# A change to a kernel

A Trainium2 kernel in Tile. Each change is traced through the code before it is run; then its result is given, and at the end why.

## The inputs

The reference program's inputs, by name, type and shape:

~~~text
x: float32 [4096, 512]
adj: float32 [4096, 4096]
L0_gnn_Wq: float32 [512, 512]
L0_gnn_bq: float32 [512]
L0_gnn_Wk: float32 [512, 512]
L0_gnn_bk: float32 [512]
L0_gnn_Wv: float32 [512, 512]
L0_gnn_bv: float32 [512]
L1_gnn_W1: float32 [512, 128]
L1_gnn_b1: float32 [128]
L1_gnn_W2: float32 [128, 512]
L1_gnn_b2: float32 [512]
~~~

## The kernel

This version passes the check below.

~~~python
import math
from collections import defaultdict
from contextlib import ExitStack
import concourse.bass as bass
import concourse.tile as tile
from concourse import mybir
from concourse.bass import ts
from concourse.masks import make_identity
from concourse._compat import with_exitstack
F32 = mybir.dt.float32
AF = mybir.ActivationFunctionType
ALU = mybir.AluOpType
AX = mybir.AxisListType
PSUM = bass.MemoryType.PSUM
DRAM = bass.MemoryType.DRAM
P = 128
W = 512
CW = 1024
@with_exitstack
def tile_graph_attention_then_gcn(
    ctx: ExitStack,
    tc: tile.TileContext,
    x: bass.AP,
    xT: bass.AP,
    adj: bass.AP,
    adjT: bass.AP,
    wqT: bass.AP,
    wkT: bass.AP,
    wvT: bass.AP,
    bq: bass.AP,
    bk: bass.AP,
    bv: bass.AP,
    w1: bass.AP,
    b1: bass.AP,
    w2: bass.AP,
    b2: bass.AP,
    out: bass.AP,
):
    nc = tc.nc
    N, D = x.shape
    H = w1.shape[1]
    NT = N // P
    ND = D // P
    NG = N // W
    NP = NT // 2
    HW = W // 2
    NCK = N // CW
    PER = W // P
    HALF_SCALE = 0.5 / math.sqrt(D)
    EPS = 1e-5
    ctx.enter_context(tc.manual_schedule())
    const = ctx.enter_context(tc.tile_pool(name="const", bufs=1))
    dram = ctx.enter_context(tc.tile_pool(name="dram", bufs=1, space=DRAM))
    psum = ctx.enter_context(tc.tile_pool(name="psum", bufs=2, space=PSUM))
    ident = const.tile([P, P], F32, name="ident")
    ones = const.tile([P, P], F32, name="ones")
    half_t = const.tile([P, 1], F32, name="half_t")
    bq_t = const.tile([P, ND], F32, name="bq_t")
    bk_t = const.tile([P, ND], F32, name="bk_t")
    b1_t = const.tile([P, 2], F32, name="b1_t")
    t_sb = const.tile([P, NT, H], F32, name="t_sb")
    c_sb = const.tile([P, NT], F32, name="c_sb")
    c0_t = const.tile([P, 1], F32, name="c0_t")
    ub_t = const.tile([P, ND], F32, name="ub_t")
    u_d = [dram.tile([P, 7, 2, HW], F32, name=f"u_d{g}") for g in range(NG)]
    s_d = {
        (k, d): dram.tile([P, 2, 2, P], F32, name=f"s_d{k}_{d}")
        for k in range(4)
        for d in range(NG)
    }
    BLOCKS = ((0, 2), (2, 4), (4, 8), (8, 12), (12, 16))
    xs_d = {a: dram.tile([P, 4, b - a, 2 * P], F32, name=f"xs_d{a}") for a, b in BLOCKS}
    x1_d = [dram.tile([P, 2, D], F32, name=f"x1_d{i}") for i in range(NT // 2)]
    utp = ctx.enter_context(tc.tile_pool(name="utp", bufs=8, side="right"))
    att = ctx.enter_context(ExitStack())
    sap = att.enter_context(tc.tile_pool(name="sap", bufs=8, side="right"))
    accp = att.enter_context(tc.tile_pool(name="accp", bufs=1, side="right"))
    bcp = att.enter_context(tc.tile_pool(name="bcp", bufs=1, side="right"))
    small = att.enter_context(tc.tile_pool(name="small", bufs=4, side="right"))
    xnp = att.enter_context(tc.tile_pool(name="xnp", bufs=3, side="right"))
    form = ExitStack()
    mp = form.enter_context(tc.tile_pool(name="mp", bufs=1, side="right"))
    m_t = mp.tile([P, ND, D], F32, name="m_t")
    g_t = mp.tile([P, D], F32, name="g_t")
    xtp = form.enter_context(tc.tile_pool(name="xtp", bufs=2, side="right"))
    uop = form.enter_context(tc.tile_pool(name="uop", bufs=1, side="right"))
    def bank(tag, name, bufs=1):
        return psum.tile([P, W], F32, tag=tag, name=name, bufs=bufs)
    m_tags = ["m0", "m1"]
    def mbank(name):
        m_tags.append(m_tags.pop(0))
        return bank(m_tags[-1], name)
    S1, S2, S3, S4, A11, A12, A22 = range(7)
    B11, B21, B22, T1, T2, T3, T4 = range(7)
    B12 = T4
    OPERANDS = {1: (A11, B11), 2: (A12, B21), 3: (S4, B22), 4: (A22, T4), 5: (S1, T1),
                6: (S2, T2), 7: (S3, T3)}
    ORDER = (1, 2, 6, 7, 5, 4, 3)
    UT, UO, XTS, SA, S, XN, CB, MB, MACC, LACC, O, OT, RL, XR, T = ({} for _ in range(15))
    def load_xts(b):
        XTS[b] = xtp.tile([P, ND, W], F32, tag="xt", name=f"xt{b}")
        nc.sync.dma_start(XTS[b], xT[:, ts(b, W)].rearrange("(c p) i -> p c i", p=P))
    def u_products(b):
        ps = {}
        def one(o, c):
            def go():
                if c == 0:
                    ps[o] = bank("o", f"psu{b}_{o}", 4)
                nc.tensor.matmul(
                    ps[o], m_t[:, c, ts(o, P)], XTS[b][:, c, :], start=c == 0, stop=c == ND - 1
                )
                if c == ND - 1:
                    if o == 0:
                        if b:
                            UO[b] = uop.tile([P, 7, 2, HW], F32, tag="ut", name=f"uo{b}")
                        else:
                            for k in ORDER:
                                new_operand(0, k)
                    pair = (B11, B12) if o < 2 else (B21, B22)
                    if b:
                        to = UO[b][:, pair[0] : pair[1] + 1 : pair[1] - pair[0], o % 2, :]
                        todo = [(to, ps[o].rearrange("p (h i) -> p h i", h=2))]
                    else:
                        todo = [
                            (UT[0, pair[h]][:, o % 2, :], ps[o][:, ts(h, HW)]) for h in range(2)
                        ]
                    for to, src in todo:
                        nc.scalar.activation(
                            to, src, AF.Identity, bias=ub_t[:, o : o + 1], scale=HALF_SCALE
                        )
                    if o == ND - 1:
                        if b:
                            combine_u(nc.gpsimd, {k: UO[b][:, k] for k in range(7)})
                            nc.gpsimd.dma_start(u_d[b], UO[b])
                        else:
                            combine_u(nc.vector, {k: UT[0, k] for k in range(7)})
            return go
        return [one(o, c) for o in range(ND) for c in range(ND)]
    def combine_u(eng, ut):
        for out_, a, b_ in ((T1, B12, B11), (T2, B22, T1), (T3, B22, B12), (T4, B21, T2)):
            eng.tensor_tensor(ut[out_], ut[a], ut[b_], ALU.subtract)
    def new_operand(g, k):
        b = OPERANDS[k][1]
        UT[g, b] = utp.tile([P, 2, HW], F32, tag="ut", name=f"ut{g}_{b}")
        return b
    def load_operand(g, k):
        b = new_operand(g, k)
        nc.sync.dma_start(UT[g, b], u_d[g][:, b])
    PLAIN = {A11: (0, 0), A12: (2, 0), A22: (2, 1)}
    def plain(d, a):
        c, t = PLAIN[a]
        return XTS[d].rearrange("p c (t a j) -> p c t a j", t=2, j=P)[:, c : c + 2, t]
    def form_s(d):
        a11, a12, a22 = (plain(d, a) for a in (A11, A12, A22))
        a21 = XTS[d].rearrange("p c (t a j) -> p c t a j", t=2, j=P)[:, 0:2, 1]
        for a in (A11, A12, A22):
            SA[0, d, a] = plain(d, a)
        for a in (S1, S2, S3, S4):
            SA[0, d, a] = sap.tile([P, 2, 2, P], F32, tag="sa", name=f"sa0_{d}_{a}")
        s1, s2, s3, s4 = (SA[0, d, a] for a in (S1, S2, S3, S4))
        tt = nc.vector.tensor_tensor
        return [
            lambda: tt(s1, a21, a22, ALU.add),
            lambda: tt(s2, s1, a11, ALU.subtract),
            lambda: tt(s3, a11, a21, ALU.subtract),
            lambda: tt(s4, a12, s2, ALU.subtract),
        ]
    def store_s(d):
        for a in (S1, S2, S3, S4):
            nc.sync.dma_start(s_d[a, d], SA[0, d, a])
    def load_s(g, d, k):
        a = OPERANDS[k][0]
        SA[g, d, a] = sap.tile([P, 2, 2, P], F32, tag="sa", name=f"sa{g}_{d}_{a}")
        if a in PLAIN:
            c, t = PLAIN[a]
            src = xT[c * P : (c + 2) * P, d * W + t * 2 * P : d * W + (t + 1) * 2 * P]
            nc.sync.dma_start(
                SA[g, d, a].rearrange("p c a j -> p c (a j)"),
                src.rearrange("(c p) i -> p c i", p=P),
            )
        else:
            nc.sync.dma_start(SA[g, d, a], s_d[a, d])
    def sum_x(q):
        w = t_sb[:, ts(q % 3, 8), :].rearrange("p (a b) c -> p a (b c)", a=4)
        a11, a21, a12, a22 = (w[:, k] for k in range(4))
        nc.sync.dma_start(
            w.rearrange("p (t a) c -> p t (a c)", t=2),
            x[ts(q // 2, W), :].rearrange("(t j p) d -> j p t d", p=P, t=2)[q % 2],
        )
        def row_part(r):
            if q >= PER // 2:
                row_parts(q // 2 * PER + q % 2 + 2 * r, w[:, 2 * r : 2 * r + 2].rearrange("p a d -> p (a d)"))
        def add():
            tt = nc.gpsimd.tensor_tensor
            tt(a22, a21, a22, ALU.add)
            tt(a21, a21, a11, ALU.subtract)
            tt(a11, a22, a11, ALU.subtract)
            tt(a12, a12, a11, ALU.subtract)
        def store():
            a = max(a for a, _ in BLOCKS if a <= q)
            nc.gpsimd.dma_start(xs_d[a][:, :, q - a, :], w)
        T["sum_x", q] = row_part, add, store
    def begin_scores(g, d):
        S[g, d] = adjp.tile([P, 2, 2, W], F32, tag="adj", name=f"s{g}_{d}")
        s = S[g, d].rearrange("p t j i -> p (t j) i")
        nc.scalar.copy(s, CB[g].unsqueeze(1).to_broadcast([P, 4, W]))
    def add_scores(g, d):
        s = S[g, d].rearrange("p t j i -> p (t j) i")
        nc.gpsimd.dma_start(
            s,
            adjT[ts(d, 4 * P), ts(g, W)].rearrange("(t p) i -> p t i", p=P),
            accum_op=ALU.add,
        )
    def pair(g, q):
        return S[g, q // 2][:, :, q % 2]
    def spread(col, name):
        dg = sap.tile([P, PER, P], F32, tag="sa", name=f"diag{name}")
        nc.vector.tensor_tensor(
            dg,
            ident.unsqueeze(1).to_broadcast([P, PER, P]),
            col.unsqueeze(2).to_broadcast([P, PER, P]),
            ALU.mult,
        )
        T["diag", name] = dg
    def in_every_row(name, into):
        dg = T.pop(("diag", name))
        ps = mbank(f"bc{name}")
        nc.tensor.matmul(ps, ones, dg.rearrange("p r i -> p (r i)"), start=True, stop=True)
        nc.scalar.copy(into, ps)
    def load_rows(g):
        XR[g] = rowp.tile([P, PER, D], F32, tag="xr", name=f"xr{g}")
        nc.sync.dma_start(XR[g], x[ts(g, W), :].rearrange("(r p) d -> p r d", p=P))
    def row_parts(i, xr):
        product = t_sb[:, 24 : 24 + PER, :].rearrange("p a b -> p (a b)")
        nc.vector.scalar_tensor_tensor(
            product, xr, 1.0, g_t, ALU.mult, ALU.mult, accum_out=c_sb[:, i : i + 1]
        )
    def add_c0(g):
        c = c_sb[:, ts(g, PER)]
        nc.vector.tensor_scalar(c, c, c0_t, None, ALU.add)
        spread(c, f"c{g}")
    def row_consts(g):
        CB[g] = bcp.tile([P, W], F32, tag="cb", name=f"cb{g}")
        in_every_row(f"c{g}", CB[g])
    def qk(g, d, k, j):
        if k == 1 and j == 0:
            T["X"] = bank("x", f"X{g}_{d}")
        if k in (2, 7) and j == 0:
            T["Y"] = bank("y", f"Y{g}_{d}_{k}")
        a, b = OPERANDS[k]
        for c in range(2):
            nc.tensor.matmul(
                T["X" if k in (1, 6, 5, 3) else "Y"][:, ts(j, HW)],
                SA[g, d, a][:, c, j, :],
                UT[g, b][:, c, :],
                start=k in (1, 2, 7) and j == 0 and c == 0,
                stop=c == 1,
                skip_group_check=True,
            )
    def qk_read(g, d, k):
        ps = T["X" if k in (1, 6, 5, 3) else "Y"].rearrange("p (j i) -> p j i", j=2)
        h, i = {1: (0, 0), 2: (0, 0), 6: (1, 0), 7: (1, 1), 5: (1, 1), 4: (1, 0), 3: (0, 1)}[k]
        ck = S[g, d][:, h, :, ts(i, HW)]
        nc.vector.tensor_tensor(ck, ps, ck, ALU.add)
    def new_max(g, q, h):
        ck = pair(g, q)
        if q == 0:
            if h == 0:
                MACC[g] = accp.tile([P, W], F32, tag="macc", name=f"macc{g}")
                nc.vector.tensor_tensor(MACC[g], ck[:, 0, :], ck[:, 1, :], ALU.max)
        else:
            nc.vector.tensor_tensor(MACC[g], MACC[g], ck[:, h, :], ALU.max)
    def turn(acc, name):
        ps = mbank(name)
        for r in range(PER):
            nc.tensor.transpose(ps[:, ts(r, P)], acc[:, ts(r, P)], ident)
        return ps.rearrange("p (r j) -> p r j", j=P)
    def turn_max(g):
        ps = turn(MACC[g], f"mt{g}")
        m = small.tile([P, PER], F32, tag="m", name=f"m{g}")
        nc.vector.tensor_reduce(m, ps, AX.X, ALU.max)
        spread(m, f"m{g}")
    def spread_max(g):
        MB[g] = bcp.tile([P, W], F32, tag="mb", name=f"mb{g}")
        in_every_row(f"m{g}", MB[g])
    def shift(g, q, h):
        ck = pair(g, q)[:, h, :]
        nc.vector.tensor_tensor(ck, ck, MB[g], ALU.subtract)
    def exps(g, q):
        ck = pair(g, q)
        nc.scalar.activation(ck, ck, AF.Exp, scale=2.0)
    def sums(g, q):
        ck = pair(g, q)
        if q == 0:
            LACC[g] = accp.tile([P, W], F32, tag="lacc", name=f"lacc{g}")
            nc.gpsimd.tensor_tensor(LACC[g], ck[:, 0, :], ck[:, 1, :], ALU.add)
        else:
            for h in range(2):
                nc.gpsimd.tensor_tensor(LACC[g], LACC[g], ck[:, h, :], ALU.add)
    PHASES = [(g, a, b, k) for g in range(NG) for a, b in BLOCKS for k in ORDER]
    def load_x(n):
        g, a, b, k = PHASES[n]
        pool = xnp2 if n % 4 == 3 else xnp
        XN[n] = pool.tile([P, b - a, 2 * P], F32, tag="xn", name=f"xn{n}")
        plain = {1: (0, 0), 2: (1, 0), 4: (1, 1)}
        if k in plain:
            t, f = plain[k]
            src = x.rearrange("(d t j p) f -> t p d j f", p=P, t=2, j=2)[t]
            for d in range(a // 2, b // 2):
                nc.sync.dma_start(
                    XN[n][:, 2 * d - a : 2 * d - a + 2], src[:, d, :, ts(f, 2 * P)]
                )
        else:
            nc.sync.dma_start(XN[n], xs_d[a][:, {6: 0, 7: 1, 3: 2, 5: 3}[k]])
    def quarters(g, q):
        ck = pair(g, q)
        return ck[:, 0, :HW], ck[:, 0, HW:], ck[:, 1, :HW], ck[:, 1, HW:]
    def px_t2(g, q):
        b11, b12, _, b22 = quarters(g, q)
        nc.gpsimd.tensor_tensor(b12, b12, b11, ALU.subtract)
        nc.gpsimd.tensor_tensor(b12, b22, b12, ALU.subtract)
    def px_t34(g, q):
        b = pair(g, q)[:, :, :HW]
        t2 = pair(g, q)[:, 0, HW:].unsqueeze(1).to_broadcast([P, 2, HW])
        nc.vector.tensor_tensor(b, b, t2, ALU.subtract)
    def px_t1(g, q):
        _, t2, _, b22 = quarters(g, q)
        nc.vector.tensor_tensor(t2, b22, t2, ALU.subtract)
    px_reads = []
    def px_read(g, first, k):
        letter = "PX" if k in (1, 6, 5, 3) else "PY"
        ps = T[letter].rearrange("p (f i) -> p f i", f=2)
        f, i = {1: (0, 0), 2: (0, 0), 6: (1, 0), 7: (1, 1), 5: (1, 1), 4: (1, 0), 3: (0, 1)}[k]
        to = OT[g][:, 2 * f : 2 * f + 2, ts(i, HW)]
        def go():
            if first and k in (1, 6, 7, 3):
                nc.scalar.copy(to, ps)
            else:
                nc.vector.tensor_tensor(to, ps, to, ALU.add)
        px_reads.append((letter, go))
    def read_px(letters=("PX", "PY")):
        for one in list(px_reads):
            if one[0] in letters:
                px_reads.remove(one)
                one[1]()
    PX_US = 0.43
    def px_items(g):
        def one(n, q, f):
            _, a, b, k = PHASES[n]
            def go():
                if q == a and f == 0:
                    if n + 3 < len(PHASES):
                        load_x(n + 3)
                    if k in (6, 5, 3, 4):
                        read_px(("PY",) if k == 4 else ("PX",))
                    if k == 1 and a == 0:
                        OT[g] = rowp.tile([P, ND, W], F32, tag="ot", name=f"ot{g}")
                    if k in (1, 2, 7):
                        T["PX" if k == 1 else "PY"] = bank("o", f"p{n}", 4)
                begins = k in (1, 2, 7) and q == a
                nc.tensor.matmul(
                    T["PX" if k in (1, 6, 5, 3) else "PY"][:, ts(f, HW)],
                    XN[n][:, q - a, ts(f, P)],
                    quarters(g, q)[{1: 0, 2: 2, 6: 1, 7: 0, 5: 1, 4: 2, 3: 3}[k]],
                    start=begins and f == 0,
                    stop=q == b - 1,
                    skip_group_check=True,
                )
                if f == 1:
                    if k == 6:
                        px_t34(g, q)
                    if k == 7:
                        px_t1(g, q)
                    if q == b - 1:
                        px_read(g, a == 0, k)
            return PX_US, go
        return [
            one(n, q, f)
            for n, (g_, a, b, k) in enumerate(PHASES)
            if g_ == g
            for q in range(a, b)
            for f in range(2)
        ]
    def row_sums(g):
        ps = turn(LACC[g], f"l{g}")
        l = small.tile([P, PER], F32, tag="l", name=f"l{g}")
        nc.vector.tensor_reduce(l, ps, AX.X, ALU.add)
        RL[g] = small.tile([P, PER], F32, tag="rl", name=f"rl{g}")
        nc.vector.reciprocal(RL[g], l)
    def add_bv(g):
        xr = XR[g]
        for r in range(PER):
            nc.gpsimd.tensor_tensor(xr[:, r, :], xr[:, r, :], bv_t, ALU.add)
    def norm_stats(pool, r):
        stats = pool.tile([P, nc.vector.BN_STATS_DIM], F32, tag="stats", name="stats")
        nc.vector.bn_stats(stats, r)
        mv = pool.tile([P, nc.vector.BN_AGGR_DIM], F32, tag="mv", name="mv")
        nc.vector.bn_aggr(mv, stats)
        rstd = pool.tile([P, 1], F32, tag="rstd", name="rstd")
        nc.gpsimd.tensor_scalar(rstd, mv[:, 1:2], EPS, None, ALU.add)
        nc.gpsimd.tensor_tensor(rstd, rstd, half_t, ALU.pow)
        shift = pool.tile([P, 1], F32, tag="shift", name="shift")
        nc.gpsimd.tensor_scalar(shift, mv[:, 0:1], rstd, -1.0, ALU.mult, ALU.mult)
        return shift, rstd
    def norm_apply(r, shift, rstd):
        nc.scalar.activation(r, r, AF.Identity, bias=shift, scale=rstd)
    def layer_norm(pool, r):
        norm_apply(r, *norm_stats(pool, r))
    def rows_out(g, r, c):
        if c == 0 and r == 0:
            read_px()
        if c == 0:
            T["ro"] = mbank(f"x1_{g}_{r}")
        ps = T["ro"]
        nc.tensor.matmul(
            ps, OT[g][:, c, ts(r, P)], wv_t[:, c, :], start=c == 0, stop=c == ND - 1
        )
        if c == ND - 1:
            xr = XR[g][:, r, :]
            nc.vector.scalar_tensor_tensor(xr, ps, RL[g][:, r : r + 1], xr, ALU.mult, ALU.add)
            T["norm", g, r] = norm_stats(small, xr)
    def rows_norm(g, r):
        norm_apply(XR[g][:, r, :], *T.pop(("norm", g, r)))
    def add_b2(g, r):
        xb = sap.tile([P, D], F32, tag="sa", name=f"xb{g}_{r}")
        nc.gpsimd.tensor_tensor(xb, XR[g][:, r, :], b2_t, ALU.add)
        i = g * PER + r
        nc.gpsimd.dma_start(x1_d[i // 2][:, i % 2], xb)
    def project(g, r):
        ps = mbank(f"x1ps{g}_{r}")
        for c in range(ND):
            nc.tensor.transpose(ps[:, ts(c, P)], XR[g][:, r, ts(c, P)], ident)
        x1t = rowp.tile([P, ND, P], F32, tag="x1t", name=f"x1t{g}_{r}")
        nc.scalar.copy(x1t.rearrange("p c i -> p (c i)"), ps)
        T["x1t", g, r] = x1t
    def project2(g, r):
        x1t = T.pop(("x1t", g, r))
        ps = mbank(f"tps{g}_{r}")
        for c in range(ND):
            nc.tensor.matmul(
                ps[:, :H], x1t[:, c, :], w1_t[:, c, :], start=c == 0, stop=c == ND - 1
            )
        nc.vector.tensor_copy(t_sb[:, g * PER + r, :], ps[:, :H])
    def row_items(g, between):
        def item(us, f, *args):
            return us, lambda: f(*args)
        def out(r):
            return [item(0.86, rows_out, g, r, c) for c in range(ND)]
        def norm(r):
            return [item(0, rows_norm, g, r), item(0, add_b2, g, r)]
        def pro(r):
            return [item(0.44, project, g, r)]
        def pro2(r):
            return [item(0.9, project2, g, r)]
        w = between
        return [
            *out(0), *out(1), *norm(0), *out(2), *norm(1), *out(3), *norm(2), *w(2), *pro(0),
            *norm(3), *w(2), *pro(1), *w(2), *pro2(0), *w(2), *pro(2), *w(2), *pro2(1), *w(2),
            *pro(3), *w(2), *pro2(2), *w(4), *pro2(3),
        ]
    with tc.tile_pool(name="wqk", bufs=1) as wp:
        wk_t = wp.tile([P, ND, D], F32, name="wk_t")
        wq_t = wp.tile([P, ND, D], F32, name="wq_t")
        wk_n = wp.tile([P, ND, D], F32, name="wk_n")
        wq_n = wp.tile([P, ND, D], F32, name="wq_n")
        bq_r = wp.tile([P, W], F32, name="bq_r")
        bk_r = wp.tile([P, W], F32, name="bk_r")
        g_c = wp.tile([P, ND], F32, name="g_c")
        nc.scalar.dma_start(bk_t, bk)
        nc.scalar.dma_start(bq_t, bq)
        for w_t, wT in ((wq_t, wqT), (wk_t, wkT)):
            for o in range(2):
                nc.sync.dma_start(
                    w_t[:, :, ts(o, D // 2)],
                    wT.rearrange("(c p) o -> p c o", p=P)[:, :, ts(o, D // 2)],
                )
        make_identity(nc, ident)
        nc.gpsimd.memset(ones, 1.0)
        nc.gpsimd.memset(half_t, -0.5)
        load_xts(0)
        rows0 = t_sb[:, : PER * PER, :].rearrange("p (r a) b -> p r (a b)", r=PER)
        nc.sync.dma_start(rows0, x[:W, :].rearrange("(r p) d -> p r d", p=P))
        load_xts(1)
        for i in range(4):
            nc.gpsimd.dma_start(
                b1_t[ts(i // 2, H // 2), i % 2 : i % 2 + 1], b1[ts(i % 2, H // 2), :]
            )
        def evict(n, out_, in_):
            if n % 2:
                nc.vector.tensor_copy(out_, in_)
            else:
                nc.scalar.copy(out_, in_)
        def times(w_t, b_r, into):
            product = t_sb[:, 24 : 24 + PER, :].rearrange("p a b -> p (a b)")
            for c in range(into.shape[1]):
                nc.vector.scalar_tensor_tensor(
                    product,
                    w_t[:, c, :],
                    HALF_SCALE,
                    b_r,
                    ALU.mult,
                    ALU.mult,
                    accum_out=into[:, c : c + 1],
                )
        for name, b_t, b_r in (("bk", bk_t, bk_r), ("bq", bq_t, bq_r)):
            spread(b_t, name)
            in_every_row(name, b_r)
        for w_t, w_n in ((wq_t, wq_n), (wk_t, wk_n)):
            for o in range(ND):
                ps = bank("o", f"psw{o}", 4)
                for c in range(ND):
                    nc.tensor.transpose(ps[:, ts(c, P)], w_t[:, c, ts(o, P)], ident)
                evict(o, w_n[:, o, :], ps)
        times(wq_t, bk_r, g_c)
        spread(g_c, "g")
        times(wk_t, bq_r, ub_t)
        for a in range(ND):
            ps = bank("o", f"psm{a}", 4)
            for o in range(ND):
                nc.tensor.matmul(
                    ps, wq_n[:, o, ts(a, P)], wk_n[:, o, :], start=o == 0, stop=o == ND - 1
                )
            evict(a, m_t[:, a, :], ps)
            if a == 1:
                in_every_row("g", g_t)
                times(bq_r.unsqueeze(1), bk_r, c0_t)
                for r in range(PER):
                    row_parts(r, rows0[:, r, :])
                add_c0(0)
    SLOTS = 12
    adjp = ctx.enter_context(tc.tile_pool(name="adjp", bufs=SLOTS))
    first = u_products(0)
    for f in first[:ND]:
        f()
    row_consts(0)
    begin_scores(0, 0)
    add_scores(0, 0)
    for f in form_s(0):
        f()
    for f in first[ND:]:
        f()
    hooks = defaultdict(list)
    def at(unit, n, f, *args):
        n += unit * len(ORDER)
        hooks[n // len(ORDER), n % len(ORDER)].append(lambda: f(*args))
    def run(unit, n):
        for f in hooks.pop((unit, n), ()):
            f()
    work = {}
    work[0] = 11, [(0.86, f) for g in range(1, 6) for f in u_products(g)]
    work[11] = 7, [(0.86, f) for g in range(6, NG) for f in u_products(g)]
    for g in range(2, NG):
        at(max((g - 1) * ND * ND // 7 - 1, 0), 0, load_xts, g)
    formed = {}
    for d in range(NG):
        if d:
            at(2 * d - 2, 4, lambda d: formed.update({d: form_s(d)}), d)
            for n in range(4):
                at(2 * d - 2, 4 + 3 * n, lambda d, n: formed[d][n](), d, n)
        at(2 * d, 1, store_s, d)
    for q in range(NP):
        at(max(q - 1, 0), 0, sum_x, q)
        for r in range(2):
            at(q, 3 + 2 * r, lambda q, r: T["sum_x", q][0](r), q, r)
        at(q, 6, lambda q: T["sum_x", q][1](), q)
        at(q + 1, 2, lambda q: T["sum_x", q][2](), q)
    HH = H // 2
    ST = {}
    def left(src, a, q):
        t, h = {A11: (0, 0), A12: (1, 0), A22: (1, 1)}[a]
        return src[:, 2 * q + t, ts(h, HH)]
    def sums_of(src, into, half, qa, qb):
        if qa == half:
            for a in (S1, S2, S3, S4):
                into[a, half] = utp.tile([P, 2, HW], F32, tag="ut", name=f"st{len(into)}")
        v = src.rearrange("p (q t) (g h) -> p t g q h", t=2, g=2)[:, :, :, qa:qb]
        a11, a21, a12, a22 = (v[:, t, h] for t in range(2) for h in range(2))
        s1, s2, s3, s4 = (
            into[a, half].rearrange("p c (q h) -> p (c q) h", h=HH)[:, qa - half : qb - half]
            for a in (S1, S2, S3, S4)
        )
        tt = nc.gpsimd.tensor_tensor
        tt(s1, a21, a22, ALU.add)
        tt(s2, s1, a11, ALU.subtract)
        tt(s3, a11, a21, ALU.subtract)
        tt(s4, a12, s2, ALU.subtract)
    def sum_t(half, qa, qb):
        sums_of(t_sb, ST, half, qa, qb)
    ORDER1 = (1, 2, 6, 5, 7, 4, 3)
    BANKS = {1: "x", 2: "y", 6: "o", 5: "o", 7: "o", 4: "o", 3: "m0"}
    loads = []
    UNITS = []
    parts = []
    blocks = [(0, 0, 512), (0, 2048, 512), (1, 0, 512), (1, 2048, 256)]
    for n, (_, i0, w) in enumerate(blocks):
        pairs = 512 // w
        for q in range(0, NP, pairs):
            UNITS.append((n, q, pairs))
            for s in range(2):
                if pairs == 1:
                    loads.append((2 * q * P, 2, i0 + s * 2 * w, 2 * w))
                else:
                    loads.append((2 * (q + s) * P, 2, i0, 4 * w))
    i0 = 2048 + 1024
    for cols in (W, W // 2, W // 2):
        parts.append((i0, cols, len(loads)))
        per = 2048 // cols
        loads += [(j * P, per, i0, cols) for j in range(0, NT, per)]
        i0 += cols
    assert i0 == N
    CK, TT, BK = {}, {}, {}
    def load_to(u):
        while len(CK) < min(2 * u + 2, len(loads)):
            j, tiles, i, cols = loads[len(CK)]
            ck = adjp.tile([P, tiles, cols], F32, tag="adj", name=f"ck{len(CK)}")
            nc.sync.dma_start(
                ck, adjT[j : j + tiles * P, i : i + cols].rearrange("(t p) i -> p t i", p=P)
            )
            CK[len(CK)] = ck
    def right(u, i, half, b):
        pairs = UNITS[u][2]
        w = 512 // pairs
        m, s = (2 * u + half, 0) if pairs == 1 else (2 * u + i, half)
        if b in (T1, T3, T2):
            return TT[m][:, (T1, T3, T2).index(b), ts(s, w)]
        t, h = {B11: (0, 0), T4: (0, 1), B21: (1, 0), B22: (1, 1)}[b]
        return CK[m].rearrange("p t (s h w) -> p t s h w", h=2, w=w)[:, t, s, h]
    def b_side(u):
        def views(m):
            w = 512 // UNITS[u][2]
            v = CK[m].rearrange("p t (s h w) -> p t h s w", h=2, w=w)
            return v, TT[m].rearrange("p k (s w) -> p k s w", w=w)
        def t13(m):
            TT[m] = adjp.tile([P, 3, W], F32, tag="adj", name=f"tt{m}")
            v, t = views(m)
            nc.vector.tensor_tensor(t[:, :2], v[:, :, 1], v[:, 0], ALU.subtract)
        def t2(m):
            v, t = views(m)
            nc.vector.tensor_tensor(t[:, 2], v[:, 1, 1], t[:, 0], ALU.subtract)
        def t4(m):
            v, t = views(m)
            nc.vector.tensor_tensor(v[:, 0, 1], v[:, 1, 0], t[:, 2], ALU.subtract)
        return [lambda f=f, m=m: f(m) for f in (t13, t2, t4) for m in (2 * u, 2 * u + 1)]
    def open_block(n):
        w = blocks[n][2]
        BK[n] = {
            k: bank(BANKS[k], f"b{n}_{k}", 4 if BANKS[k] == "o" else 1)[:, :w] for k in (1, 2)
        }
    def product(u, k):
        n, q0, pairs = UNITS[u]
        if k not in BK[n]:
            w = blocks[n][2]
            BK[n][k] = bank(BANKS[k], f"b{n}_{k}", 4 if BANKS[k] == "o" else 1)[:, :w]
        src, sums = (h_sb, SH) if blocks[n][0] else (t_sb, ST)
        a, b = OPERANDS[k]
        for i in range(pairs):
            q = q0 + i
            if a in (A11, A12, A22):
                lhs = left(src, a, q)
            else:
                lhs = sums[a, q // 8 * 8].rearrange("p c (q h) -> p (c q) h", h=HH)[:, q % 8]
            for half in range(2):
                nc.tensor.matmul(
                    BK[n][k][ts(half, HH)],
                    lhs,
                    right(u, i, half, b),
                    start=q == 0,
                    stop=q == NP - 1,
                )
    def strassen(n, beside, done=()):
        w = blocks[n][2]
        mine = [u for u, (b, _, _) in enumerate(UNITS) if b == n]
        if n not in BK:
            open_block(n)
        def post(k):
            add = lambda to, a: nc.vector.tensor_tensor(to, BK[n][k], a, ALU.add)
            if k == 1:
                C[n] = [
                    pools[1].tile([P, 2 * w], F32, tag=c, name=f"{c}{n}", padded_shape=[P, 2 * W])
                    for c in ("cl", "ch")
                ]
            c11, c12, c21, c22 = (c[:, ts(i, w)] for c in C[n] for i in range(2))
            if k == 1:
                nc.scalar.copy(c21, BK[n][k])
            elif k == 2:
                add(c11, c21)
            elif k == 6:
                add(c21, c21)
            elif k == 5:
                add(c12, c21)
            elif k == 7:
                add(c22, c12)
                add(c21, c21)
            elif k == 4:
                add(c21, c21)
            else:
                add(c12, c12)
        for u in mine:
            load_to(u + 2)
            ahead = b_side(u + 1) if u + 1 < len(UNITS) else []
            for s, k in enumerate(ORDER1):
                if s < len(ahead):
                    ahead[s]()
                for f in beside.pop(7 * (u - mine[0]) + s, ()):
                    f()
                if (u, k) not in done:
                    product(u, k)
                if u == mine[-1]:
                    post(k)
        assert not beside
    C, SH, pools = {}, {}, []
    spare = [(u, k) for u in range(3) for k in (1, 2)]
    EARLY, MID, LATE = (1, 2, 4), (2, 4, 6), (3, 5, 6)
    PREP = [
        (1, LATE), (2, EARLY), (2, LATE), (3, MID), (4, EARLY), (4, LATE), (5, EARLY), (5, LATE),
        (6, MID), (7, MID), (8, EARLY), (8, LATE), (9, MID), (10, MID), (11, MID), (12, MID),
    ]
    for n in range(NG * NG * len(ORDER)):
        (g, d), k = divmod(n // len(ORDER), NG), ORDER[n % len(ORDER)]
        if g:
            unit, place = divmod(2 * (n - 5), len(ORDER))
            at(unit, place, load_s, g, d, k)
    for g in range(NG):
        s0 = g * NP
        s1 = s0 + NP
        if g:
            for n, k in enumerate(ORDER):
                at(s0 - 2 + (2 * n + 1) // 7, (2 * n + 1) % 7, load_operand, g, k)
            at(s0 - 2, 1, add_c0, g)
            at(s0 - 2, 3, row_consts, g)
        for q in range(NP):
            d, j = divmod(q, 2)
            if (g or d) and j == 0:
                at(s0 + q - 2, 4, begin_scores, g, d)
                at(s0 + q - 2, 5, add_scores, g, d)
            for h in range(2):
                n = 1 + 3 * (2 * j + h) if d < NP // 2 - 1 else 2 * j + h
                at(s0 + 2 * d + 2 + n // 7, n % 7, new_max, g, q, h)
            unit, (n0, n1, n2) = PREP[q]
            at(s1 + unit, n0, shift, g, q, 0)
            at(s1 + unit, n1, shift, g, q, 1)
            at(s1 + unit, n1, exps, g, q)
            at(s1 + unit, n2, sums, g, q)
            at(s1 + unit, n2, px_t2, g, q)
        at(s1, 5, turn_max, g)
        at(s1 + 1, 1, spread_max, g)
        if g < NG - 1:
            at(s1 + 13, 4, row_sums, g)
        at(s1 + 14, 0, load_rows, g)
        at(s1 + 15, 0, add_bv, g)
        px = px_items(g)
        if g == NG - 1:
            for n, (u, k) in enumerate(spare):
                px.insert((8, 14, 20, 26, 90, 150)[n], (0.86, lambda u=u, k=k: product(u, k)))
        if g:
            px.reverse()
            by = 3 if g == NG - 1 else 1
            items = row_items(g - 1, lambda n: [px.pop() for _ in range(n * by)])
            work[s1 + 1] = NP, items + px[::-1]
        else:
            work[s1 + 3] = NP - 2, px
    at(NP + 2, 3, load_x, 0)
    at(NP + 2, 4, load_x, 1)
    at(NP + 2, 5, load_x, 2)
    last_unit = (NG + 1) * NP + 1
    at(last_unit - 5, 0, lambda: [sum_t(0, 0, 8), sum_t(8, 8, 14)])
    at(NG * NP + 1, 0, load_to, 1)
    at(NG * NP + 7, 0, load_to, 2)
    for s_, f in enumerate(b_side(0)):
        at(last_unit - 4, 2 * s_, f)
    at(NG * NP + 1, 0, open_block, 0)
    todo, per_gap, owed = [], 0.0, 0.0
    for unit in range(last_unit):
        if unit == NP + 2:
            form.close()
            wvp = att.enter_context(tc.tile_pool(name="wvp", bufs=1, side="right"))
            bv_t = wvp.tile([P, D], F32, name="bv_t")
            b2_t = wvp.tile([P, D], F32, name="b2_t")
            wv_t = wvp.tile([P, ND, D], F32, name="wv_t")
            w1_t = wvp.tile([P, ND, H], F32, name="w1_t")
            rowp = att.enter_context(tc.tile_pool(name="rows", bufs=1, side="right"))
            xnp2 = att.enter_context(tc.tile_pool(name="xnp2", bufs=1, side="right"))
        if unit == NP + 6:
            nc.sync.dma_start(wv_t, wvT.rearrange("(c p) o -> p c o", p=P))
            nc.sync.dma_start(w1_t, w1.rearrange("(c p) h -> p c h", p=P))
            nc.sync.dma_start(bv_t, bv.to_broadcast([P, D]))
            nc.sync.dma_start(b2_t, b2.to_broadcast([P, D]))
        if unit in work:
            assert not todo
            units, todo = work.pop(unit)
            per_gap, owed = sum(us for us, _ in todo) / (units * len(ORDER)), 0.0
        for n in range(len(ORDER)):
            run(unit, n)
            g, place = divmod(unit * len(ORDER) + n, NP * len(ORDER))
            d, place = divmod(place, 2 * len(ORDER))
            k, j = ORDER[place // 2], place % 2
            ready = len(px_reads)
            if g < NG:
                qk(g, d, k, j)
                if j == 1:
                    qk_read(g, d, k)
            for _ in range(ready):
                px_reads.pop(0)[1]()
            owed += per_gap
            while todo and owed > 0.2:
                us, f = todo.pop(0)
                owed -= us
                f()
    assert not todo and not work
    assert not hooks
    g = NG - 1
    beside = defaultdict(list)
    def put(n, f, *args):
        beside[n].append(lambda: f(*args))
    m_tags[:] = ["m1"]
    put(3, read_px)
    put(3, row_sums, g)
    for r in range(PER):
        for c in range(ND):
            put(9 + 6 * r, rows_out, g, r, c)
        put(14 + 6 * r, rows_norm, g, r)
        put(14 + 6 * r, add_b2, g, r)
        put(35 + 6 * r, project, g, r)
        put(38 + 6 * r, project2, g, r)
    put(60, sum_t, 8, 14, 16)
    def last_pools():
        att.close()
        return [
            ctx.enter_context(tc.tile_pool(name=name, bufs=bufs, side="right"))
            for name, bufs in (("hp", 1), ("cp", 1), ("yp", 4), ("rows1", 6), ("small1", 4))
        ]
    put(61, lambda: pools.extend(last_pools()))
    strassen(0, beside, spare)
    hp, _, yp, rowp, small = pools
    h_sb = hp.tile([P, NT, H], F32, name="h_sb")
    w2_t = hp.tile([H, D], F32, name="w2_t")
    nc.gpsimd.dma_start(w2_t, w2)
    def relu(cs):
        for h, c in enumerate(cs):
            nc.scalar.activation(c, c, AF.Relu, bias=b1_t[:, h : h + 1])
    def h_rows(n, c, h, g):
        ps = mbank(f"hps{n}_{h}_{g}")
        for k in range(4):
            nc.tensor.transpose(ps[:, ts(k, P)], c[:, ts(4 * g + k, P)], ident)
        to = h_sb[:, ts(n, NT // 2), :].rearrange("p (s r) c -> p s r c", s=2)
        nc.scalar.copy(
            to[:, :, ts(g, 4), ts(h, HH)], ps.rearrange("p (r s c) -> p s r c", s=2, c=HH)
        )
    def beside_h(n, c, late):
        put(0, relu, c)
        for i in range(4):
            put(8 + 3 * i, h_rows, n, c[i // 2], i // 2, i % 2)
        put(late, sums_of, h_sb, SH, 8 * n, 8 * n, 8 * n + 8)
    beside_h(0, C[0], 58)
    strassen(1, beside)
    beside_h(1, C[1], 19)
    strassen(2, beside)
    XP, pending = {}, []
    def load_pair(i):
        if i < NT // 2:
            XP[i] = rowp.tile([P, 2, D], F32, tag="x1", name=f"xp{i}")
            nc.gpsimd.dma_start(XP[i], x1_d[i])
    def out_row(uT, i):
        if i % 2 == 0:
            load_pair(i // 2 + 4)
        ps = mbank(f"ops{i}")
        nc.tensor.matmul(ps, uT, w2_t, start=True, stop=True)
        y = XP[i // 2][:, i % 2]
        nc.vector.tensor_tensor(y, ps, y, ALU.add)
        layer_norm(small, y)
        nc.scalar.dma_start(out[ts(i, P), :], y)
    def rows_of(n, cs):
        _, i0, w = blocks[n]
        for s in range(2):
            y = yp.tile([P, 2 * w], F32, tag="y", name=f"y{n}_{s}", padded_shape=[P, 1024])
            for h, c in enumerate(cs):
                nc.scalar.dma_start(y[ts(h, HH)], c[ts(s, HH)])
            for r in range(2 * w // P):
                pending.append((y[:, ts(r, P)], i0 // P + s * (2 * w // P) + r))
    def some_rows(n):
        for _ in range(min(n, len(pending))):
            out_row(*pending.pop(0))
    put(0, rows_of, 2, C[2])
    for i in range(4):
        put(1, load_pair, i)
    for n in range(18, 54, 6):
        put(n, some_rows, 1)
    strassen(3, beside)
    m_tags[:] = ["m0", "m1"]
    for n, (i0, cols, ld) in enumerate(parts):
        acc = bank("o", f"acce{n}", 4)[:, :cols]
        per = 2048 // cols
        for j in range(NT):
            if j % (2 * per) == 0:
                load_to((ld + j // per) // 2 + 5)
            if n == 0 and j == 0:
                rows_of(3, C[3])
            if j % (2, 5, 10)[n] == (1, 3, 4)[n]:
                some_rows(1)
            nc.tensor.matmul(
                acc,
                h_sb[:, j, :],
                CK[ld + j // per][:, j % per, :],
                start=j == 0,
                stop=j == NT - 1,
            )
        uT = yp.tile([P, cols], F32, tag="y", name=f"uTe{n}", padded_shape=[P, 1024])
        nc.vector.tensor_copy(uT, acc)
        pending += [(uT[:, ts(r, P)], i0 // P + r) for r in range(cols // P)]
    some_rows(len(pending))
def kernel(**inputs):
    import numpy as np
    import concourse.bacc as bacc
    from concourse.bass_utils import run_bass_kernel_spmd
    a = {n: np.asarray(v) for n, v in inputs.items()}
    x, adj = a["x"], a["adj"]
    def columns(b):
        return b.reshape(-1, P).T
    laid_out = {
        "x": x,
        "xT": x.T,
        "adj": adj,
        "adjT": adj.T,
        "wqT": a["L0_gnn_Wq"].T,
        "wkT": a["L0_gnn_Wk"].T,
        "wvT": a["L0_gnn_Wv"].T,
        "bq": columns(a["L0_gnn_bq"]),
        "bk": columns(a["L0_gnn_bk"]),
        "bv": a["L0_gnn_bv"].reshape(1, -1),
        "w1": a["L1_gnn_W1"],
        "b1": a["L1_gnn_b1"].reshape(-1, 1),
        "w2": a["L1_gnn_W2"],
        "b2": a["L1_gnn_b2"].reshape(1, -1),
    }
    nc = bacc.Bacc("TRN2", target_bir_lowering=False, num_devices=1)
    arrays, args = {}, {}
    for name, v in laid_out.items():
        v = np.ascontiguousarray(v)
        arrays[f"in_{name}_dram"] = v
        args[name] = nc.dram_tensor(
            f"in_{name}_dram", v.shape, mybir.dt.from_np(v.dtype), kind="ExternalInput"
        ).ap()
    args["out"] = nc.dram_tensor("out_0_dram", x.shape, F32, kind="ExternalOutput").ap()
    with tile.TileContext(nc) as tc:
        tile_graph_attention_then_gcn(tc, **args)
    r = run_bass_kernel_spmd(nc, [arrays], core_ids=[0])
    return r.results[0]["out_0_dram"]
~~~

## The check

Each version is built for the chip and then run in the instruction-level simulator with its race detector on. The run must end, and the outputs must be finite and agree with the reference within bounds. A version can fail by a data race, a semaphore race, a deadlock, NaN or inf, wrong values, a read of memory that it has not written, or a refusal by the build. The simulator fills memory that was never written with NaN and refuses most reads of bytes that still belong to an earlier tile. Tile gives a tile its slot at its first write; tiles of one tag take their slots in the order in which the code first writes them, while other ready work may be reordered; a deadlock over slots is found when the kernel is built.

## Change 1, to the kernel above

~~~diff
--- before.py
+++ after.py
@@ -53,7 +53,7 @@
     dram = ctx.enter_context(tc.tile_pool(name="dram", bufs=1, space=DRAM))
     psum = ctx.enter_context(tc.tile_pool(name="psum", bufs=2, space=PSUM))
     ident = const.tile([P, P], F32, name="ident")
-    ones = const.tile([P, P], F32, name="ones")
+    ones = const.tile([P, 1], F32, name="ones")
     half_t = const.tile([P, 1], F32, name="half_t")
     bq_t = const.tile([P, ND], F32, name="bq_t")
     bk_t = const.tile([P, ND], F32, name="bk_t")
@@ -96,6 +96,9 @@
     OPERANDS = {1: (A11, B11), 2: (A12, B21), 3: (S4, B22), 4: (A22, T4), 5: (S1, T1),
                 6: (S2, T2), 7: (S3, T3)}
     ORDER = (1, 2, 6, 7, 5, 4, 3)
+    FAST_V = range(NG - 2)
+    QUARTER = {1: (0, 0), 2: (0, 0), 6: (1, 0), 7: (1, 1), 5: (1, 1), 4: (1, 0), 3: (0, 1)}
+    L = {}
     UT, UO, XTS, SA, S, XN, CB, MB, MACC, LACC, O, OT, RL, XR, T = ({} for _ in range(15))
     def load_xts(b):
         XTS[b] = xtp.tile([P, ND, W], F32, tag="xt", name=f"xt{b}")
@@ -225,7 +228,9 @@
     def in_every_row(name, into):
         dg = T.pop(("diag", name))
         ps = mbank(f"bc{name}")
-        nc.tensor.matmul(ps, ones, dg.rearrange("p r i -> p (r i)"), start=True, stop=True)
+        nc.tensor.matmul(
+            ps, ones.to_broadcast([P, P]), dg.rearrange("p r i -> p (r i)"), start=True, stop=True
+        )
         nc.scalar.copy(into, ps)
     def load_rows(g):
         XR[g] = rowp.tile([P, PER, D], F32, tag="xr", name=f"xr{g}")
@@ -386,18 +391,26 @@
         l = small.tile([P, PER], F32, tag="l", name=f"l{g}")
         nc.vector.tensor_reduce(l, ps, AX.X, ALU.add)
         RL[g] = small.tile([P, PER], F32, tag="rl", name=f"rl{g}")
-        nc.vector.reciprocal(RL[g], l)
+        if g in FAST_V:
+            L[g] = l
+            nc.vector.scalar_tensor_tensor(RL[g], l, EPS, l, ALU.mult, ALU.mult)
+        else:
+            nc.vector.reciprocal(RL[g], l)
     def add_bv(g):
         xr = XR[g]
         for r in range(PER):
             nc.gpsimd.tensor_tensor(xr[:, r, :], xr[:, r, :], bv_t, ALU.add)
-    def norm_stats(pool, r):
+            if g in FAST_V:
+                nc.scalar.activation(
+                    xr[:, r, :], xr[:, r, :], AF.Copy, scale=L[g][:, r : r + 1]
+                )
+    def norm_stats(pool, r, eps=EPS):
         stats = pool.tile([P, nc.vector.BN_STATS_DIM], F32, tag="stats", name="stats")
         nc.vector.bn_stats(stats, r)
         mv = pool.tile([P, nc.vector.BN_AGGR_DIM], F32, tag="mv", name="mv")
         nc.vector.bn_aggr(mv, stats)
         rstd = pool.tile([P, 1], F32, tag="rstd", name="rstd")
-        nc.gpsimd.tensor_scalar(rstd, mv[:, 1:2], EPS, None, ALU.add)
+        nc.gpsimd.tensor_scalar(rstd, mv[:, 1:2], eps, None, ALU.add)
         nc.gpsimd.tensor_tensor(rstd, rstd, half_t, ALU.pow)
         shift = pool.tile([P, 1], F32, tag="shift", name="shift")
         nc.gpsimd.tensor_scalar(shift, mv[:, 0:1], rstd, -1.0, ALU.mult, ALU.mult)
@@ -419,6 +432,52 @@
             xr = XR[g][:, r, :]
             nc.vector.scalar_tensor_tensor(xr, ps, RL[g][:, r : r + 1], xr, ALU.mult, ALU.add)
             T["norm", g, r] = norm_stats(small, xr)
+    def rows_out_fast(g, k, j):
+        ot = OT[g].rearrange("p (f c) (h i) -> p f h c i", f=2, h=2)
+        a11, a12, a21, a22 = (ot[:, f, h] for h in range(2) for f in range(2))
+        tt = nc.vector.tensor_tensor
+        def read(k):
+            ps = T["VX" if k in (1, 6, 5, 3) else "VY"].rearrange("p (j o) -> p j o", j=2)
+            h, i = QUARTER[k]
+            to = XR[g][:, 2 * h : 2 * h + 2, ts(i, HW)]
+            tt(to, ps, to, ALU.add)
+        def stats(*rs):
+            for r in rs:
+                T["norm", g, r] = norm_stats(small, XR[g][:, r, :], RL[g][:, r : r + 1])
+        if (k, j) == (1, 0):
+            read_px()
+            T["s3"] = rowp.tile([P, 2, HW], F32, tag="x1t", name=f"s3_{g}")
+            tt(T["s3"], a11, a21, ALU.subtract)
+            tt(a21, a21, a22, ALU.add)
+        if j == 0 and k in (1, 2, 7):
+            if k != 1 and m_tags[0] == T["v tag"]:
+                m_tags.reverse()
+            T["VX" if k == 1 else "VY"] = mbank(f"v{g}_{k}")
+            if k == 1:
+                T["v tag"] = m_tags[-1]
+        lhs = {1: a11, 2: a12, 6: a11, 7: T["s3"], 5: a21, 4: a22, 3: a12}[k]
+        for c in range(2):
+            nc.tensor.matmul(
+                T["VX" if k in (1, 6, 5, 3) else "VY"][:, ts(j, HW)],
+                lhs[:, c, ts(j, P)],
+                WV[OPERANDS[k][1]][:, c, :],
+                start=k in (1, 2, 7) and j == 0 and c == 0,
+                stop=c == 1,
+                skip_group_check=True,
+            )
+        n = ORDER.index(k)
+        if j == 0 and n:
+            read(ORDER[n - 1])
+            if k == 2:
+                tt(a11, a21, a11, ALU.subtract)
+            if k == 6:
+                tt(a12, a12, a11, ALU.subtract)
+            if k == 3:
+                stats(2, 3)
+        if (k, j) == (3, 1):
+            T["last", g] = lambda: (read(3), stats(0, 1))
+    def rows_last(g):
+        T.pop(("last", g))()
     def rows_norm(g, r):
         norm_apply(XR[g][:, r, :], *T.pop(("norm", g, r)))
     def add_b2(g, r):
@@ -453,6 +512,13 @@
         def pro2(r):
             return [item(0.9, project2, g, r)]
         w = between
+        if g in FAST_V:
+            return [
+                *(item(0.86, rows_out_fast, g, k, j) for k in ORDER for j in range(2)),
+                *w(1), item(0, rows_last, g), *norm(2), *norm(3), *w(2), *pro(2), *norm(0), *w(2),
+                *pro(3), *norm(1), *w(2), *pro2(2), *w(2), *pro(0), *w(2), *pro2(3), *w(2),
+                *pro(1), *w(2), *pro2(0), *w(4), *pro2(1),
+            ]
         return [
             *out(0), *out(1), *norm(0), *out(2), *norm(1), *out(3), *norm(2), *w(2), *pro(0),
             *norm(3), *w(2), *pro(1), *w(2), *pro2(0), *w(2), *pro(2), *w(2), *pro2(1), *w(2),
@@ -778,6 +844,10 @@
             b2_t = wvp.tile([P, D], F32, name="b2_t")
             wv_t = wvp.tile([P, ND, D], F32, name="wv_t")
             w1_t = wvp.tile([P, ND, H], F32, name="w1_t")
+            wvs_t = wvp.tile([P, 3, 2, HW], F32, name="wvs_t")
+            v = wv_t.rearrange("p (f c) (h o) -> p f h c o", f=2, h=2)
+            WV = {B11: v[:, 0, 0], T3: v[:, 0, 1], B21: v[:, 1, 0], B22: v[:, 1, 1]}
+            WV.update({b: wvs_t[:, n] for n, b in enumerate((T1, T2, T4))})
             rowp = att.enter_context(tc.tile_pool(name="rows", bufs=1, side="right"))
             xnp2 = att.enter_context(tc.tile_pool(name="xnp2", bufs=1, side="right"))
         if unit == NP + 6:
@@ -785,6 +855,14 @@
             nc.sync.dma_start(w1_t, w1.rearrange("(c p) h -> p c h", p=P))
             nc.sync.dma_start(bv_t, bv.to_broadcast([P, D]))
             nc.sync.dma_start(b2_t, b2.to_broadcast([P, D]))
+        if unit == NP + 10:
+            b12 = WV[T3]
+            for to, a, b_ in (
+                (T1, b12, B11), (T2, WV[B22], T1), (T3, WV[B22], None), (T4, WV[B21], T2)
+            ):
+                nc.gpsimd.tensor_tensor(WV[to], a, b12 if b_ is None else WV[b_], ALU.subtract)
+        if unit == max(FAST_V) * NP + 2 * NP + 14:
+            nc.sync.dma_start(WV[T3], wvT[: 2 * P, HW:].rearrange("(c p) o -> p c o", p=P))
         if unit in work:
             assert not todo
             units, todo = work.pop(unit)
~~~

### Trace

**Step 1, the hunks.**
- `ones` shrinks from [P,P] to [P,1].
- `FAST_V`, `QUARTER` and `L` are new names.
- `in_every_row` uses `ones.to_broadcast([P, P])` as the stationary operand.
- `row_sums` keeps `l` and writes EPS·l² into `RL[g]`. `add_bv` scales `XR` on ScalarE. `norm_stats` takes `eps`.
- `rows_out_fast` and `rows_last` use PSUM tags m0/m1, in-place sums in `OT[g]`, and `s3` in tag "x1t".
- `row_items` gets another order.
- `wvs_t` [P,3,2,256] and the `WV` views are added, with subtractions at unit NP+10 and a reload of `WV[T3]`.

**Step 2, sizes.** `assert i0 == N` gives 2048+1024+512+256+256 = 4096. So NG=8, NT=32, NP=16. The widths give D=512, ND=4, H=128, and `FAST_V` is 0..5.

**Step 3, does `wvs_t` fit?** Small tiles are taken at 32 B.
- const: 512 (ident) + 16384 (t_sb) + 128 (c_sb) + 7·32 = 17248.
- adjp: 12·8192 = 98304. Left side: 115552.
- Right side: utp 16384, sap 16384, accp 4096, bcp 4096, small 7·4·32 = 896, xnp 3·4096 = 12288.
- wvp: 2048+2048+8192+2048+6144 = 20480. rows: 8192+8192+2048 = 18432. xnp2: 4096. Right side: 97152.

The total is 212704. The Trainium skill's SBUF page gives about 208 KiB usable, about 212,800, so about 100 B remain. With the old 512 B `ones` it would be 213184, too much. The shrink is what makes room. Any constants reserved by the builder are not printed.

**Step 4, the broadcast stationary.** `nc.gpsimd.memset(ones, 1.0)` still writes all of `ones`. Dim 0 steps one row and the later dim has step 0, so every column of the stationary is one. The operand is in SBUF, and the product is still the column sum of `dg`.

**Step 5, the scaled norm.** XR becomes l(x+bv), and the unnormalised product is added, so the row is l times the old row. Its variance is l² times the old one, and the eps is `(l·EPS)·l`. Mean and rstd scale consistently, so the normalised row is unchanged. `L[g]` is set at unit s1+13 and read at s1+15. The next tile of tag "l" (4 slots) comes 16 units later. Copy with a [P,1] scale uses a per-partition operand that ScalarE takes.

**Step 6, the algebra.** `ot[:, f, h]` over h then f gives a11=(f0,h0), a12=(f1,h0), a21=(f0,h1), a22=(f1,h1). This is row half by contraction half. S3=a11−a21 goes to a separate tile, then a21 becomes S1.
- At (2,0), a11 becomes S1−A11=S2, after both k=1 matmul pairs.
- At (6,0), a12 becomes A12−S2=S4, after both k=2 pairs.
- `WV` holds T1=B12−B11, T2=B22−T1, T3=B22−B12 and T4=B21−T2. T3 overwrites B12 after T1 has read it.
- C11=P1+P2. C21 reads X=P1+P6, then Y=P7+P4. C22 reads Y=P7, then X=P1+P6+P5. C12 reads X=P1+P6+P5+P3.

All four are right, with the sign carried by T4. Rows 2 and 3 are complete after `read(4)` at (3,0), where `stats(2, 3)` stands. Rows 0 and 1 follow `read(3)`.

**Step 7, accumulation bits.** `start` occurs only at j=0, c=0 of k=1, 2, 7. It clears the whole bank's bits, so the j=1 half overwrites on its first matmul and later k accumulate. Each read is issued before the next product into its bank: `read(1)` at (2,0) before k=6, `read(6)` at (7,0) before k=5, `read(5)` at (4,0) before k=3, `read(7)` at (5,0) before k=4. `read(2)` at (6,0) precedes the new VY at k=7.

**Step 8, can another `mbank` call land on VX's bank while it is held?** That would block PE for ever. Work for g' starts at unit s1'+1. The total is about 14·0.86+4·0.44+4·0.9+224·0.43 = 113.7, so per_gap is 1.015. Item (1,0) runs at place 0; (1,1) and (2,0) at place 1; (7,0) at place 5; (3,1) at unit s1'+2, place 4; `rows_last` at place 5. The hooks that call `mbank` are at 16k−2 (row_consts), (16k,5) (turn_max), (s1'+1,1) (spread_max) and s1+13 (row_sums). Only `spread_max` falls inside. After VX, m_tags=[other, vtag], so it takes `other`. At (2,0), m_tags[0] is vtag, and `m_tags.reverse()` puts VY on `other`, freed by the `nc.scalar.copy` into MB. At k=7 the same reverse repeats. No call meets the held bank.

**Step 9, `OT` and the early `w(1)`.** It runs one px item before `rows_last`, which makes the dict entry `OT[g+1]`; the slot's first write is the k=1 read after item 4, when all reads of `OT[g]` have been issued. `rows_last` itself touches only VX and XR.

**Step 10, tag "x1t" with one slot.** `s3` is last read by k=7, long before `project(2)`. The x1t_3 copy waits for `project2(2)`, so ScalarE stands still meanwhile. Does PE then need a later ScalarE result?
- pro(3) is at s1'+3 place 0 and pro2(2) at place 1; px 6 and 7 between are k=2 in PY. The k=1 copy was popped at place 0, before pro(3).
- pro(0) is at place 3, with pro2(3) at place 4. Px 10 and 11 (k=6) need the k=1 copy, already ahead in ScalarE's queue.
- pro(1) is at place 6, with pro2(0) at the next unit's place 0. Px 14 and 15 are k=7, and the k=6 copy was popped before pro(1).

No cycle arises. The m banks alternate, and each is released by a copy whose awaited PE work is ahead.

**Step 11, tag "sa".** `norm(2)` and `norm(3)` take two slots together. Six loaded operands plus two `xb` tiles are eight, the pool's `bufs=8`. The next `load_s` reuses an operand whose product has been issued.

**Step 12, `wv_t` over time.** It is loaded at unit 22 and combined at 26. First fast use is at 33, the last about 114. The reload at 80+32+14=126 restores rows 0..255, columns 256..511. That is exactly the overwritten quarter, before `row_items(6)` at 129. Groups 6 and 7 keep the reciprocal, so their `rows_out` is consistent.

**Step 13, forecast.** No fault was found. The riskiest new access is VY's allocation beside the held VX, closed by `m_tags.reverse()`. After it come the about 100 B of space left and the one-slot x1t order. A pass is forecast, with a build refusal for space as the main alternative.

Verdict before the run: it passes the check (chance of passing: 86 in 100).

### Result

The version passed the check. It also gave the right result on a Trainium2 chip.

## Why change 1 passed

A near version deadlocked:

~~~text
DeadlockException: Deadlock detected!
Tile sa2_1_6_2341 (needed by I-2342, InstDMACopy from kernel.py::180) is waiting for a slot of tag 'sa' of pool 'sap' (bufs=8); all of that tag's slots are held by sa2_0_0_2195, sa2_0_3_2227, sa2_0_6_2209, sa2_1_0_2319, sa2_1_1_2285, sa2_1_2_2305, sa2_1_4_2243, sa2_1_5_2268.
Tile v0_2_2295 (needed by I-2296, InstMatmult from kernel.py::458) is waiting for a slot of tag 'm0' of pool 'psum' (bufs=1); all of that tag's slots are held by v0_1_2282.
If the tiles on a line above must be live at the same time, raise bufs= for their tag or give some of them another tag.
  line 1020, in kernel: with tile.TileContext(nc) as tc:
~~~

From that version to this one:

~~~diff
--- before.py
+++ after.py
@@ -451,7 +451,9 @@
             tt(a21, a21, a22, ALU.add)
         if j == 0 and k in (1, 2, 7):
-            if k == 7:
-                m_tags.append(m_tags.pop(0))
+            if k != 1 and m_tags[0] == T["v tag"]:
+                m_tags.reverse()
             T["VX" if k == 1 else "VY"] = mbank(f"v{g}_{k}")
+            if k == 1:
+                T["v tag"] = m_tags[-1]
         lhs = {1: a11, 2: a12, 6: a11, 7: T["s3"], 5: a21, 4: a22, 3: a12}[k]
         for c in range(2):
~~~

The easiest place to break was the choice of PSUM bank for `VY`. `mbank` alternates m0 and m1, one slot each. `VX` is held from k=1 to `read(3)`. per_gap is about 1.015, so only item (1,0) runs at the first place of the unit. At place 1 the hook `spread_max` of the next group calls `mbank` before item (2,0). It takes the other bank, and the rotation then points at `VX`'s bank again.

The near version rotated only at `k == 7`, so k=2 took that bank. The message shows it: v0_2 (I-2296) waits for tag m0, held by v0_1. `VX` cannot be released, because products 6, 5 and 3, which still accumulate in it, come later in code order. The line about tag 'sa' is likely a consequence: operands stay held while products stand still.

Here `if k != 1 and m_tags[0] == T["v tag"]: m_tags.reverse()` sends `VY` to the other bank. That bank is freed by the copy into the next group's `MB` at k=2, and by `read(2)` at k=7. The rule comes from the code and the message: where each engine keeps its written order, a tag with one slot cannot serve a second tile while the first still has uses written later on the engine that waits to write the second. The near version's deadlock was found in the build, so nothing of it reached a chip.

The trace in hindsight. Step 8 decided it. It placed `spread_max` between (1,0) and (2,0), and the near version's message names that very bank. One clause is too narrow: step 9 says that `rows_last` touches only VX and XR, but it also runs `stats(0, 1)`, which reads `RL[g]` and writes tiles of pool `small`; it does not touch `OT`, so step 9's conclusion stands. Recounted: 212704 B used, about 100 B under about 212,800; per_gap 113.72/112; reload at unit 126 before `row_items(6)` at 129. Step 3's doubt about unprinted builder constants is settled: the build found space. Step 10's one-slot x1t order and step 4's step-0 stationary also held, in the simulator and on the chip. Step 11's "Six loaded operands" was asserted without a count; the pass shows only that the slots sufficed.

To carry over. When a change holds one tile of a two-tag rotation across other code, list every call that advances the rotation in that interval, hooks of the next group included, and check which tag each later allocation receives.
